# A change to a kernel

A Trainium2 kernel in Tile. Each change is traced through the code before it is run; then its result is given, and at the end why.

## The inputs

From the reference program:

~~~python
kernel_name = 'mk_adj_resnorm_d4_adj_512_45ee3c'
~~~

The reference program's inputs, by name, type and shape:

~~~text
x: float32 [2708, 512]
adj: float32 [2708, 2708]
L0_gnn_W: float32 [512, 512]
L0_gnn_b: float32 [512]
L1_gnn_W: float32 [512, 512]
L1_gnn_b: float32 [512]
L2_gnn_W_stack: float32 [2, 512, 1024]
L3_gnn_W: float32 [8, 512, 64]
L3_gnn_b: float32 [8, 64]
~~~

## The kernel

This version passes the check below. Parts that the changes do not touch are left out, as marked.

~~~python
from contextlib import ExitStack
import concourse.bass as bass
import concourse.tile as tile
from concourse import mybir
from concourse.masks import make_identity
from concourse._compat import with_exitstack
FP = mybir.dt.float32
FR = mybir.dt.float32r
BF = mybir.dt.bfloat16
I32 = mybir.dt.int32
U8 = mybir.dt.uint8
AF = mybir.ActivationFunctionType
# ... lines 13 to 16 left out
P = 128
N = 2708
D = 512
NB = 22
NP = NB * P
DC = D // P
BANK = 512
CH = [(0, 512), (512, 512), (1024, 512), (1536, 512), (2048, 384), (2432, 276)]
GROUPS = [(0, 4), (4, 8), (8, 12), (12, 16), (16, 19), (19, 22)]
# ... lines 26 to 29 left out
QUARTERS, QW = 4, P // 4
ONLY, REST = 2, 4
LISTS = QUARTERS * ONLY + REST
PAD = 16
PAIR = D + 2 * P
FAR = 4096
PAGES, WIDES = 87, 11
TWO = 3
# ... lines 38 to 67 left out
class Kernel:
    def __init__(self, ctx, tc, x_in, x_t, adj, adj_t, w0, b0, w1, b1, w2, w2_t, w3, b3, out):
# ... lines 70 to 76 left out
        self.small = ctx.enter_context(tc.tile_pool(name="small", bufs=4))
        scratch = ctx.enter_context(tc.tile_pool(name="scratch", bufs=1, space=DRAM))
# ... lines 79 to 103 left out
        self.turned = [
            [
                scratch.tile([P, DC, w], FP, tag=f"t{s}_{k}", name=f"t{s}_{k}")
                for k, (_, w) in enumerate(CH)
            ]
            for s in range(2)
# ... lines 110 to 136 left out
    def load_w(self, pool, src, width, name, bufs=1):
# ... lines 138 to 164 left out
        ps = pool.tile([P, DC, P], FP, tag="tr", name=f"tr_{name}")
# ... lines 166 to 169 left out
        ps = pool.tile([P, D], FP, tag="mm", name=f"mm_{name}")
# ... lines 171 to 175 left out
    def attention(self, before, after):
        nc, tc, small = self.nc, self.tc, self.small
        with ExitStack() as ctx:
# ... lines 179 to 182 left out
            rows, turned, wpool = pool("rows", 4), pool("turned", 3), pool("wpool", 1)
# ... lines 184 to 189 left out
            wst = gat.tile([P, DC, N], FP, tag="wst", name="wst")
# ... lines 191 to 256 left out
            def finish(i, acc, rden, last):
# ... lines 258 to 262 left out
                first = rows.tile([P, D], FP, tag="before", name=f"xb{i}", bufs=2)
# ... lines 264 to 268 left out
            for layer in range(2):
                w = self.load_w(wpool, self.w2[layer], 2 * D, f"w_2{layer}")
                for i in range(NB):
                    ps = self.transposed(ps_tr, x[i], f"x{i}")
                    xt = turned.tile([P, DC, P], FP, tag="t", name=f"xt{i}")
# ... lines 274 to 289 left out
    def general(self):
        nc, tc, small = self.nc, self.tc, self.small
        ones, ones_b, rdeg, dis = self.ones[:, 0:1], self.ones_b[:, 0:1], self.rdeg, self.dis
        def layer(number, source, weights, scale, bias, epilogue):
            with ExitStack() as ctx:
# ... lines 295 to 298 left out
                rows, turned = pool("g_rows", 4), pool("g_turned", 3)
# ... lines 300 to 308 left out
                for i in range(NB):
                    xt = turned.tile([P, DC, P], FP, tag="t", name=f"g_xt{i}")
# ... lines 311 to 316 left out
                def count(g, at):
                    some = ap.tile([P, NB, GW], BF, tag="some", name=f"some{g}", bufs=1)
# ... lines 319 to 323 left out
                    def rest():
                        for j in range(GW // P):
# ... lines 326 to 335 left out
                            nc.tensor.matmul(
                                ps[:, 1:2], part[:, bass.ts(j, P)], ones, start=True, stop=True
# ... lines 338 to 344 left out
                for g in range(NG):
                    at = ap.tile([P, NB, GW], FP, tag="at", name=f"g_at{number}_{g}")
                    nc.sync.dma_start(
                        at,
                        self.adj_t[:, bass.ts(g, GW)].rearrange("(c p) j -> p c j", p=P),
                    )
                    degrees = count(g, at) if number == 0 else None
                    for j in range(GW // P):
                        i = g * (GW // P) + j
                        acc = ps_acc.tile([P, D], FP, tag="acc", name=f"g_acc{number}_{i}")
                        for c in range(NB):
                            nc.tensor.matmul(
                                acc,
                                at[:, c, bass.ts(j, P)],
# ... lines 359 to 364 left out
                        r = rows.tile([P, D], FP, tag="row", name=f"g_r{number}_{i}")
                        o = rows.tile([P, D], FP, tag="o", name=f"g_o{number}_{i}")
# ... lines 367 to 385 left out
        given = [self.x_in[bass.ts(i, P), :] for i in range(NB)]
        layer(0, given, self.w0, None, self.b0, end0)
        layer(1, self.saved[0], self.w1, dis, self.b1, end1)
        self.attention(self.saved[1], self.saved[2])
        layer(3, self.saved[2], self.w3, None, self.b3, end3)
    def other_weights(self):
# ... lines 392 to 394 left out
        ):
            sums = self.small.tile([P, 2], FP, tag="bad_sum", name="bad_sum")
            total, some = sums[:, 0:1], sums[:, 1:2].bitcast(BF)[:, 0:1]
            nc.vector.tensor_reduce(total, self.bad, AX.X, ALU.add)
            nc.vector.tensor_scalar_min(some, total, 1.0)
            ps = ps_bad.tile([P, 1], FP, tag="bad", name="bad_ps")
            nc.tensor.matmul(ps, self.ones_b, some, start=True, stop=True)
            flag = self.small.tile([P, 1], I32, tag="flag", name="flag")
            nc.vector.tensor_scalar_min(flag, ps, 1.0)
        return nc.values_load(flag[0:1, 0:1])
def blocks_of(k):
    c0, cw = CH[k]
# ... lines 407 to 417 stand in the diff
    rest = [[QUARTERS * ONLY + t] for t in range(REST)]
    return rest + [[q * ONLY + t for q in range(QUARTERS)] for t in range(ONLY)]
def cost(columns):
    return 4 * columns / 2400
class Layer:
    def __init__(self, number, source, weights, bias):
        self.number, self.source, self.weights, self.bias = number, source, weights, bias
        self.hi, self.lo = [None] * NB, [None] * NB
        self.rows = [None] * NB
        self.acc, self.ht, self.done, self.part = {}, {}, {}, {}
# ... lines 428 to 430 left out
class Run:
    def __init__(self, *layers):
        self.layers, self.before, self.phase = layers, None, 0
        self.seq = [
            (ly, k, g) for ly in layers for k in range(len(CH)) for g in range(len(GROUPS))
        ]
class Fast:
# ... lines 438 to 441 left out
    def page(self, name, dtype=FP, shape=(P, BANK)):
        return self.pages.tile(list(shape), dtype, tag="page", name=name)
    def wide(self, name, shape=(P, D + P)):
        return self.wides.tile(list(shape), FP, tag="wide", name=name)
    def bank(self, half, name, shape=(P, BANK)):
        return self.banks[half % 2].tile(list(shape), FP, tag="bank", name=name)
    def run(self):
        kernel, nc = self.k, self.nc
        with ExitStack() as ctx:
# ... lines 451 to 455 left out
            self.banks = [pool(f"banks{h}", 4, space=PSUM) for h in range(2)]
            given = [kernel.x_in[bass.ts(i, P), :] for i in range(NB)]
            l0 = Layer(0, given, kernel.w0, kernel.b0)
            l1 = Layer(1, kernel.saved[0], kernel.w1, kernel.b1)
            l3 = Layer(3, kernel.saved[2], kernel.w3, kernel.b3)
            self.attention = attention = Attention(self)
            self.jobs, self.due, self.other, self.beats = [], None, 1, 0
            run = Run(l0, l1)
            for t in range(len(run.seq)):
                self.step(run, t)
            attention.project(attention.layers[0], 0)
            for g in range(3):
                self.ends(run, g)
                if g == 1:
                    attention.project(attention.layers[0], 1)
            run = Run(l3)
            run.seq = [(l3, k, g) for k in range(TWO) for g in range(4)]
            run.seq += [(l3, k, g) for g in (4, 5) for k in range(2)]
            run.seq += [(l3, k, g) for k in range(2, TWO) for g in (4, 5)]
            run.seq += [(l3, k, g) for k in range(TWO, len(CH)) for g in range(len(GROUPS))]
            attention.run(self.early(run))
            for j in range(*GROUPS[5]):
                l3.rows[j] = attention.made[j]
# ... lines 479 to 482 left out
            for some in (parts[:-1], parts[-1:]):
                made = []
                for i, n, ps in some:
                    made.append((i, n, self.combine(ly, k, len(made), i, n, ps)))
                self.finish(ly, k, made)
    def work(self, engine):
        while self.jobs:
            job = self.jobs[0][1]
            if self.due is None:
                self.due = next(job)
            if self.due != engine:
                return
            self.due = next(job, None)
            if self.due is not None:
                return
            self.jobs.pop(0)
    def beat(self):
        self.beats += 1
        if self.beats % 3 != 1:
            self.work(("DVE", "", "PE")[self.beats % 3])
    def packed(self, k):
        while self.jobs and self.jobs[0][0] <= k:
            self.work("PE")
            self.work("DVE")
    def early(self, run):
        seq = run.seq
        yield True
        self.load(*seq[0])
        self.load(*seq[1])
        yield True
        self.prepare(*seq[0])
        yield True
        for t in range(4 * TWO):
# ... lines 516 to 518 left out
            if t < 2:
                self.attention.need(GROUPS[t + 2][1] - 1)
# ... lines 521 to 523 left out
            if t == 4 * TWO - 1:
                self.attention.need(GROUPS[4][1] - 1)
                for j in range(*GROUPS[4]):
                    ly.rows[j] = self.attention.made[j]
# ... lines 528 to 530 left out
            for n, j in enumerate(range(*GROUPS[g])):
# ... lines 532 to 552 left out
        for _ in self.normalizing(mv, rows):
# ... lines 554 to 563 left out
    def few(self, half, name, n, columns, weights, moving):
        ps = self.bank(half, name)
        for c in range(DC):
            self.nc.tensor.matmul(
                ps[c * QW : c * QW + n, :columns], weights(c), moving(c), start=True, stop=True
            )
        return ps
    def total(self, dst, ps, n, columns):
        part = lambda c: ps[c * QW : c * QW + n, :columns]
        self.nc.vector.tensor_copy(dst, part(0))
        for c in range(1, DC):
            self.nc.vector.tensor_add(dst, dst, part(c))
# ... lines 576 to 590 left out
        nc, cw = self.nc, CH[k][1]
# ... lines 592 to 602 left out
        ly.w = []
# ... lines 604 to 607 left out
        ly.bt = self.page(f"bias{ly.number}")
# ... lines 609 to 614 left out
    def halve(self, ly, j):
        nc = self.nc
        hi = self.page(f"xh{ly.number}_{j}", FR)
        lo = self.page(f"xl{ly.number}_{j}", FR)
        s = self.k.dis[:, j : j + 1] if ly.number == 1 else 1.0
        x = ly.rows[j]
        if j == NB - 1:
            x, s = self.fold(ly, x, s)
            hi, lo = hi[:, :P], lo[:, :P]
        nc.scalar.activation(hi, x, AF.Copy, scale=s)
        nc.vector.scalar_tensor_tensor(lo, x, s, hi.bitcast(FP), ALU.mult, ALU.subtract)
        ly.hi[j], ly.lo[j], ly.rows[j] = hi, lo, None
# ... lines 627 to 637 left out
    def load(self, ly, k, g):
        c0, cw = CH[k]
# ... lines 640 to 643 left out
        if ly.number == 0:
            tiles = []
            for j in js:
# ... lines 647 to 655 left out
                few = self.k.adj_t[j * P : j * P + QW, c0 : c0 + cw]
                for d in range(DC):
                    self.nc.sync.dma_start(at[d * QW : (d + 1) * QW, :cw], few)
            ly.done["at", k, g] = tiles
# ... lines 660 to 664 left out
        if ly.number == 0 and g == (2 if k else 4):
            xt = [self.page(f"xt{k}_{c}") for c in range(DC)]
# ... lines 667 to 673 left out
        (j0, j1), cw = GROUPS[g], CH[k][1]
        at = self.page(f"at{ly.number}_{k}_{g}", U8, (P, DC, cw))
# ... lines 676 to 678 left out
    def prepare(self, ly, k, g, between=None, late=False):
        nc, (c0, cw) = self.nc, CH[k]
# ... lines 681 to 684 left out
        for j, at in zip(range(*GROUPS[g]), ats):
# ... lines 686 to 706 left out
        (c0, cw), (j0, j1) = CH[k], GROUPS[g]
# ... lines 708 to 723 left out
        for _ in self.examining:
            pass
    def examine(self, ly, k, g, ats):
        nc, cw = self.nc, CH[k][1]
# ... lines 728 to 757 left out
    def multiply(self, ly, k, g, only=None, ds=range(DC)):
        nc, cw = self.nc, CH[k][1]
        blocks = only or range(*GROUPS[g])
        two = ly.number == 3 and k < TWO
        starts, stops = ((0, 16), (15, NB - 2)) if two else ((0,), (NB - 2,))
        if blocks[0] in starts and 0 in ds:
# ... lines 764 to 766 left out
        if blocks[-1] == NB - 1:
            blocks = blocks[:-1]
            for x in (ly.hi, ly.lo) if 0 in ds else ():
                for d in range(DC):
                    few = slice(d * QW, (d + 1) * QW)
# ... lines 772 to 791 left out
        nc, cw = self.nc, CH[k][1]
        ly.both = both = self.page(f"both{k}", BF)
# ... lines 794 to 796 left out
    def degree_ends(self, ly, k):
        nc, cw, both = self.nc, CH[k][1], ly.both
        i0, n = CH[k][0] // P, len(blocks_of(k))
        ps = self.bank(k + 1, f"deg{k}")
# ... lines 801 to 816 left out
        xt = ly.done["xt", k]
# ... lines 818 to 820 left out
        for _ in self.rsqrt(self.k.dis[:, i0 : i0 + n], cnt, DEG_EPS):
# ... lines 822 to 824 left out
    def evict(self, ly, k):
        nc, cw = self.nc, CH[k][1]
        ly.ht[k] = ht = []
        xt = ly.done.pop(("xt", k), None)
# ... lines 829 to 843 left out
        for i, lo, n in sorted(blocks_of(k), key=lambda b: b[2] > QW):
# ... lines 845 to 867 left out
        for i, _, _ in blocks_of(k):
# ... lines 869 to 872 left out
        for i, _, n in blocks_of(k):
# ... lines 874 to 881 left out
    def sum(self, ly, i, n, ps):
# ... lines 883 to 887 left out
        if n <= QW:
            t = self.page(f"mm_sb{ly.number}_{i}")
            self.total(t[:n], ps, n, D)
# ... lines 891 to 902 left out
    def finish(self, ly, k, parts):
        nc, out = self.nc, []
        for i, n, x in parts:
# ... lines 906 to 908 left out
            out.append((i, o, n))
        self.normalize(ly.mv[k], [(x, o, n) for (_, n, x), (_, o, _) in zip(parts, out)])
        for i, o, n in out:
            if ly.number == 3:
                nc.sync.dma_start(self.k.out[i * P : i * P + n, :], o[:n])
            else:
                rows = n if ly.number else P
                nc.gpsimd.dma_start(self.k.saved[ly.number][i][:rows], o[:rows])
        return sorted(out, key=lambda b: b[0])
    def begin(self):
        nc, t = self.nc, self.page("begin", BF)
        nc.vector.memset(t, 1.0)
        ps = self.bank(0, "begin")
        for _ in range(7):
            nc.tensor.matmul(ps, t[:, :P], t[:, :BANK], start=True, stop=True)
    def before_products(self, run, t):
        seq = run.seq
        ly, k, g = seq[t]
        if t == 0:
            mixing = self.attention.mix(0)
            next(mixing)
            self.begin()
# ... lines 931 to 938 left out
        if ly.number == 0 and k == len(CH) - 1:
            if g < 4:
                for j in range(*GROUPS[g]):
                    self.load_rows(run.layers[1], j)
# ... lines 943 to 945 left out
        if t + 1 < len(seq) and seq[t + 1][0].number == ly.number:
            late = ly.number == 1 and (k, g) < (0, len(GROUPS) - 1)
            note = self.prepare(*seq[t + 1], late=late)
            if late:
                self.notes.append(note)
        if ly.number == 0 and g == len(GROUPS) - 2:
            self.degrees(ly, k)
        if t == 0:
            for _ in mixing:
                pass
    def step(self, run, t):
        ly, k, g = run.seq[t]
        self.other = (k + 1) % 2
# ... lines 959 to 966 stand in the diff
            next(ends)
            self.multiply(ly, k, g, ds=range(2, DC))
        else:
            self.multiply(ly, k, g)
        if g == len(GROUPS) - 1 and k in ly.begun:
            self.evict(ly, k)
        wide = CH[k][1] == BANK
        if run.before and run.phase in ((1, 3, 4, 5) if wide else (1, 5)):
            self.work("PE")
        if run.before:
            self.ends(run, run.phase)
            run.phase += 1
            if run.phase in ((3, 4, 5) if wide else (4,)):
                self.work("DVE")
# ... lines 981 to 986 left out
        if g == len(GROUPS) - 1:
            if ly.number == 3:
                self.biased(ly, k)
            if ly.number == 0:
                if k == len(CH) - 1:
                    note = self.prepare(
                        *run.seq[t + 1], between=lambda: next(ends), late=True
                    )
                else:
                    next(ends)
                next(ends)
# ... lines 998 to 1003 stand in the diff
                for _ in ends:
                    pass
                self.checked()
            run.before, run.phase = (ly, k), 0
# ... lines 1008 to 1013 stand in the diff
    def ends(self, run, g):
        nc, (ly, k) = self.nc, run.before
        if g == 0:
            run.parts = self.project(ly, k)
            run.x = []
            if ly.number == 1 and k == len(CH) - 1:
                self.beat()
        if g in (0, 1):
            for i, n, ps in run.parts[:2] if g == 0 else run.parts[2:]:
                run.x.append((i, n, self.combine(ly, k, len(run.x), i, n, ps)))
        if g == 1:
            run.o = self.finish(ly, k, run.x)
            if ly.number == 0 and k == len(CH) - 1:
                for i, o, _ in run.o:
                    run.layers[1].rows[i] = o
        if ly.number == 1 and g == 2:
            rows = [(o, n) for _, o, n in run.o]
            self.turn(rows, k, k, f"x2t{k}", self.k.turned[0][k], nc.gpsimd)
    def index(self, k):
        nc, kernel = self.nc, self.k
        i0, n, nq = CH[k][0] // P, len(blocks_of(k)), QUARTERS
        plan = self.page(f"plan{k}", BF, (P, 6, n, NB))
        names = ("some", "a", "b", "kept", "row", "which")
        tile_ = lambda name: plan[:, names.index(name), :, :]
        one, four = [P, n, NB], [P, n, nq, NB]
        flat = lambda t: t.rearrange("p n q j -> p (n q) j")
        def running(f):
            m = f.shape[1]
            for e in range(5):
                to = ups[1 + e % 2][:, :m, :]
                nc.vector.tensor_add(
                    to[:, :, PAD:], f[:, :, PAD:], f[:, :, PAD - 2**e : PAD + NB - 2**e]
                )
                f = to
            return f
        def ranks(name, f, up):
            ps = self.bank(self.other, f"{name}{k}", [P, f.shape[1], NB])
# ... lines 1051 to 1053 left out
        def over_quarters(to, a, b, f):
            nc.vector.tensor_add(a, f[:, :, 0, :], f[:, :, 1, :])
            nc.vector.tensor_add(b, f[:, :, 2, :], f[:, :, 3, :])
            nc.vector.tensor_add(to, a, b)
        yield "DVE"
# ... lines 1059 to 1064 left out
        some, a, b = (tile_(t) for t in ("some", "a", "b"))
# ... lines 1066 to 1069 left out
        nc.vector.tensor_mul(only4, f, a.unsqueeze(2).to_broadcast(four))
        up = running(only)
        yield "PE"
        rank = ranks("rank", only, up)
        yield "DVE"
        keep = self.page(f"keep{k}", BF, four)
# ... lines 1076 to 1080 left out
        place4 = self.page(f"place4{k}", FP, four)
# ... lines 1082 to 1124 left out
        sums, t = both_sums[:, :, : 2 * LISTS], both_sums[:, :, 2 * LISTS :]
        for q in range(n):
            rows, both = self.one_hot(i0 + q, row[:, q, :], which[:, q, :])
            if q == 0:
                examine()
            yield "PE"
            ps = self.bank(self.other, f"list{i0 + q}", (P, 2 * LISTS))
            for j in range(NB):
                nc.tensor.matmul(
                    ps,
                    rows[j // 8][:, j % 8, :],
# ... lines 1136 to 1139 left out
            nc.scalar.copy(sums[:, q, :], ps)
            yield "DVE"
        nc.vector.scalar_tensor_tensor(
            t, sums[:, :, LISTS:], float(P), sums[:, :, :LISTS], ALU.mult, ALU.add
        )
        nc.vector.tensor_scalar_add(kernel.givers[:, i0 : i0 + n, :], t, float(NP - 1))
    def one_hot(self, s, row, which):
        nc, kernel = self.nc, self.k
        rows = []
        for j0 in range(0, NB, 8):
            w = min(8, NB - j0)
            at_row = self.page(f"at_row{s}_{j0}", BF, (P, 8, P))
            nc.vector.tensor_tensor(
                at_row[:, :w, :],
                kernel.upto.unsqueeze(1).to_broadcast([P, w, P]),
                row[:, j0 : j0 + w].unsqueeze(2).to_broadcast([P, w, P]),
                ALU.is_equal,
            )
            rows.append(at_row)
        marks = self.page(f"marks{s}", BF, (P, NB, 3 * LISTS))
        hit, both = marks[:, :, 2 * LISTS :], marks[:, :, : 2 * LISTS]
        nc.vector.tensor_tensor(
            hit,
            kernel.upto[:, :LISTS].unsqueeze(1).to_broadcast([P, NB, LISTS]),
            which.unsqueeze(2).to_broadcast([P, NB, LISTS]),
# ... lines 1165 to 1167 left out
        nc.vector.tensor_mul(
            both[:, :, LISTS:], hit, kernel.block.unsqueeze(2).to_broadcast([P, NB, LISTS])
        )
        return rows, both
class Chunk:
    def __init__(self, ly, k):
        self.ly, self.k, self.cw = ly, k, CH[k][1]
        self.name = f"{ly.number}_{k}"
        self.blocks = blocks_of(k)
        self.s, self.masks, self.ends = {}, {}, []
        self.half = self.cw // 2
        self.seven = k in SEVEN
# ... lines 1180 to 1182 left out
        self.apart = 2 if self.seven else 1
        self.fetched, self.rden = [], None
        self.x, self.first = {}, {}
        self.rows = set()
        self.mv = None
        self.to_weigh = []
        for q, (i, _, _) in enumerate(self.blocks):
            ts = lists_of(i)
            self.to_weigh += [(q, t, t is ts[0], t is ts[-1]) for t in ts]
        self.to_fetch = [(q, t) for q, ts, _, _ in self.to_weigh for t in ts]
        self.first_fetch = self.to_fetch[0]
class AttentionLayer:
    def __init__(self, number, pairs):
# ... lines 1196 to 1201 stand in the diff
        self.f, self.k, self.nc = fast, fast.k, fast.nc
        self.page, self.bank = fast.page, fast.bank
        tc = self.k.tc
        self.scratch = self.k.ctx.enter_context(
            tc.tile_pool(name="pairs", bufs=1, space=DRAM)
        )
        self.pairs = [
            [
                self.scratch.tile([NP, 2 * PAIR + D], FP, tag=f"p{a}{b}", name=f"pairs{a}{b}")
# ... lines 1211 to 1214 left out
        self.mixed = self.scratch.tile([DC, P, D], FP, tag="mixed", name="mixed")
        self.quarter = [
            [
                self.scratch.tile(
                    [2, P, pairs_of(k)[0] * P], FP, tag=f"q{a}_{k}", name=f"quarter{a}_{k}"
# ... lines 1220 to 1224 left out
        self.sums = [
            [
                self.scratch.tile([3, P, 2, 2 * P], FP, tag=f"u{a}_{k}", name=f"sums{a}_{k}")
# ... lines 1228 to 1231 left out
        self.layers = [AttentionLayer(a, self.pairs[a]) for a in range(2)]
        self.clock, self.fetch_free, self.pending = 0.0, 0.0, []
        self.left = None
        self.to_soften = []
    def blank(self):
        t, n = self.page("blank"), NP - N
        self.nc.gpsimd.memset(t, 0.0)
        for pairs in (p for ly in self.pairs for p in ly):
            self.nc.sync.dma_start(
                pairs[N:, : 2 * PAIR + D].rearrange("j (r d) -> j r d", d=D),
                t[:n, :].unsqueeze(1).to_broadcast([n, (2 * PAIR + D) // D, D]),
            )
    def begin(self, step):
        if step == 0:
            self.load_w(self.layers[0])
        else:
            self.load_xt(self.layers[0], step - 1)
            if step == 2:
                self.load_xt(self.layers[0], 2)
    def mix(self, a):
        nc = self.nc
        w = [[self.page(f"wt{a}_{h}_{c}") for c in range(DC)] for h in range(2)]
        for c in range(DC):
            for h in range(2):
                nc.sync.dma_start(w[h][c], self.k.w2_t[a, h, bass.ts(c, P), :])
        yield True
        ps = [self.bank(1 - a, f"mix{a}_{m}") for m in range(DC)]
        def end(m):
            t = self.page(f"mixed{a}_{m}")
            nc.scalar.copy(t, ps[m])
            if a == 0:
                nc.sync.dma_start(self.mixed[m], t)
            else:
                self.layers[a].mixed.append(t)
        for e in range(DC):
            for c, m in [(e, m) for m in range(DC)] if a == 0 else [(c, e) for c in range(DC)]:
                nc.tensor.matmul(
                    ps[m], w[1][c][:, bass.ts(m, P)], w[0][c], start=(c == 0), stop=(c == DC - 1)
# ... lines 1270 to 1272 left out
            self.advance(DC * cost(D))
            yield True
        for m in range(DC) if a == 0 else ():
            end(m)
    def load_w(self, ly):
        for c in range(DC):
            t = self.page(f"w2_{ly.number}_{c}")
            self.nc.sync.dma_start(t, self.k.w2[ly.number, bass.ts(c, P), :D])
            ly.w.append(t)
            if ly.number == 0:
                t = self.page(f"mixed_{c}")
                self.nc.sync.dma_start(t, self.mixed[c])
                ly.mixed.append(t)
    def load_xt(self, ly, k):
        if k >= len(CH) or k in ly.xt:
            return
        ly.xt[k] = xt = []
        for c in range(DC):
            t = self.page(f"xt2_{ly.number}_{k}_{c}")
            self.nc.sync.dma_start(
                t[:, : CH[k][1]], self.k.turned[ly.number][k][:, c, :]
            )
            xt.append(t)
# ... lines 1296 to 1302 stand in the diff
        for m in range(DC):
            ps = self.bank(0, f"wst{a}_{k}_{m}")
            for c in range(DC):
                nc.tensor.matmul(
                    ps[:, :cw],
                    ly.mixed[c][:, bass.ts(m, P)],
                    xt[c][:, :cw],
                    start=(c == 0),
                    stop=(c == DC - 1),
                )
            t = self.page(f"wst_sb{a}_{k}_{m}")
            nc.scalar.copy(t[:, :cw], ps[:, :cw])
# ... lines 1315 to 1350 stand in the diff
        cut = lambda t, c0: t[:, c0 : c0 + wide * P]
        return (
            [cut(w[c], 0) for c in range(2)],
            [cut(w[c], h) for c in range(2)],
            [cut(w[2 + c], 0) for c in range(2)],
            [cut(w[2 + c], h) for c in range(2)],
        )
    def sum_weights(self, ly, k):
        nc, a = self.nc, ly.number
        wide = pairs_of(k)[0] * P
        a11, a21, a12, a22 = self.quarters(ly, k)
        names = ("s1", "s2", "s4")
        if k < STREAMED:
            ly.streamed[k] = [self.page(f"{n}_{a}_{k}", FP, (P, 2, wide)) for n in names]
            tiles = {
                n: [t[:, c, :] for c in range(2)] for n, t in zip(names, ly.streamed[k])
            }
        else:
            t = self.page(f"s12_{a}_{k}", FP, (P, 4, P))
            free = CH[k][1]
            tiles = {
                "s1": [t[:, c, :] for c in range(2)],
                "s2": [t[:, 2 + c, :] for c in range(2)],
                "s4": [ly.wst[k][c][:, free : free + P] for c in range(2)],
            }
        for c in range(2):
            nc.vector.tensor_add(tiles["s1"][c], a21[c], a22[c])
            nc.vector.tensor_sub(tiles["s2"][c], tiles["s1"][c], a11[c])
            nc.vector.tensor_sub(tiles["s4"][c], a12[c], tiles["s2"][c])
            nc.sync.dma_start(self.quarter[ly.number][k][c], a21[c])
        ly.sums[k] = {"a11": a11, "a12": a12, "a22": a22, "s3": a21, **tiles}
        ly.plain.add(k)
    def keep_sums(self, ly, k):
        for n, t in enumerate(ly.streamed[k]):
            self.nc.sync.dma_start(self.sums[ly.number][k][n], t)
    def load_sums(self, ly, k):
        for n, name in enumerate(("s1", "s2", "s4")):
            t = self.page(f"{name}_{ly.number}_{k}", FP, (P, 2, 2 * P))
            self.nc.sync.dma_start(t, self.sums[ly.number][k][n])
            ly.sums[k][name] = [t[:, c, :] for c in range(2)]
    def replace(self, ly, k):
        if k in ly.plain:
            ly.plain.remove(k)
            t = ly.sums[k]
            for c in range(2):
                self.nc.vector.tensor_sub(t["s3"][c], t["a11"][c], t["s3"][c])
    def restore(self, ly, k):
        for c in range(2):
            self.nc.sync.dma_start(ly.sums[k]["s3"][c], self.quarter[ly.number][k][c])
        del ly.sums[k]
        ly.plain.add(k)
    def sum_moving(self, ch):
        nc, h, cw = self.nc, ch.half, ch.cw
        b = [t[:, :h] for t in ch.xt], [t[:, h:cw] for t in ch.xt]
        for n in ("t1", "t2", "t4"):
            t = self.page(f"{n}_{ch.name}", FP, (P, 2, h))
            ch.part[n] = [t[:, c, :] for c in range(2)]
        for c in range(2):
            t1, t2, t4 = (ch.part[n][c] for n in ("t1", "t2", "t4"))
            nc.vector.tensor_sub(t1, b[1][c], b[0][c])
            nc.vector.tensor_sub(t2, b[1][2 + c], t1)
            nc.vector.tensor_sub(t4, b[0][2 + c], t2)
        ch.part["b11"], ch.part["b21"], ch.part["b22"] = b[0][:2], b[0][2:], b[1][2:]
    def replace_moving(self, ch):
        h, cw = ch.half, ch.cw
# ... lines 1416 to 1432 stand in the diff
                t["sums"][w][c][:, bass.ts(b, P)],
                ch.part[x][c],
                start=(start and c == 0),
                stop=(c == 1),
                skip_group_check=not start,
            )
        self.advance(2 * cost(ch.half))
    def pair_steps(self, ch):
        nc, h, cw = self.nc, ch.half, ch.cw
        pairs = [(k, b) for k in range(len(CH)) for b in range(pairs_of(k)[0])]
        blocks = lambda p: [CH[p[0]][0] // P + p[1] + i * pairs_of(p[0])[0] for i in range(2)]
        groups = [p[0] for p in pairs if p[0] < STREAMED and p[1] == 0]
        following = ch.k + 1 in SEVEN
        def begin(n, p):
            name = f"{ch.name}_{p[0]}_{p[1]}"
            t = {"n": n, "b": p[1], "sums": dict(ch.ly.sums[p[0]]), "j": blocks(p), "name": name}
            t["y"] = self.bank(0, f"spy{name}")
            for i, j in zip(("s", "r"), t["j"]):
                t[i] = ch.s[j] = self.page(f"s{ch.name}_{j}")
            return t
        def ahead(t):
            self.product(ch, t, 2, t["y"][:, :h], start=True)
            self.product(ch, t, 5, t["y"][:, h:cw], start=True)
            nc.scalar.copy(t["r"][:, h:cw], t["y"][:, h:cw])
        def one(t):
            t["x"] = self.bank(t["n"] % 3 // 2, f"spx{t['name']}")[:, :h]
            self.product(ch, t, 1, t["x"], start=True)
            nc.scalar.copy(t["s"][:, :h], t["x"])
        def six(t):
            self.product(ch, t, 3, t["y"][:, h:cw])
            self.product(ch, t, 6, t["x"])
            nc.scalar.copy(t["s"][:, h:cw], t["x"])
        def seven(t):
            self.product(ch, t, 7, t["x"])
            t["v"] = self.page(f"v{t['name']}")
            nc.scalar.copy(t["v"][:, :h], t["x"])
        def four(t):
            self.product(ch, t, 4, t["x"])
            nc.scalar.copy(t["r"][:, :h], t["x"])
            ch.complete.append(t["j"][1])
        def first_block(t):
            nc.vector.tensor_add(t["s"][:, :cw], t["s"][:, :cw], t["y"][:, :cw])
            ch.complete.append(t["j"][0])
# ... lines 1476 to 1478 left out
        for n, p in enumerate(pairs):
# ... lines 1480 to 1482 left out
            t = begin(n, p)
# ... lines 1484 to 1486 left out
            yield "mid"
            one(t)
            if older:
                four(older)
            if ch.k and p[1] == 0 and p[0] + 1 in groups:
                self.load_sums(ch.ly, p[0] + 1)
            if following and p == pairs[-2]:
                self.load_sums(ch.ly, 0)
            yield "end"
            if old:
                seven(old)
            yield "mid"
# ... lines 1499 to 1509 left out
        self.left = rest
        yield "end"
    def load_moving(self, ch):
        ch.xt = []
# ... lines 1514 to 1519 left out
    def scores(self, ch, j):
        nc, n, cw = self.nc, rows_of(j), ch.cw
        kc = next(k for k in range(len(CH)) if j * P < CH[k][0] + CH[k][1])
        lo = j * P - CH[kc][0]
        s = self.page(f"s{ch.name}_{j}")
        ch.s[j] = s
        wst, name = ch.ly.wst[kc], f"sp{ch.name}_{j}"
# ... lines 1527 to 1536 left out
        ps = self.bank(0, name)
# ... lines 1538 to 1549 left out
        cw = ch.cw
# ... lines 1551 to 1569 left out
        ps = self.bank(1, f"tr_top{ch.name}", (P, DC, P))
        for q, (_, lo, n) in enumerate(ch.blocks):
            nc.tensor.transpose(ps[:n, q, :], ch.top[:, lo : lo + n], self.k.ident)
        mx = self.f.small.tile([P, DC], FP, tag="mx", name=f"mx{ch.name}")
        ch.wide = self.page(f"wide{ch.name}", FP, (P, DC, P))
# ... lines 1575 to 1585 left out
        ps = self.bank(1, f"tr_mx{ch.name}")
        for q, (_, lo, n) in enumerate(ch.blocks):
# ... lines 1588 to 1601 left out
    def soften(self, ch):
        nc, v, cw = self.nc, ch.softened, ch.cw
# ... lines 1604 to 1630 left out
        to = ch.ly.pairs[ch.k % 2][j * P : j * P + n, :]
# ... lines 1632 to 1645 left out
        ps = self.bank(1, f"den{ch.name}", (P, DC))
        for q, (_, lo, w) in enumerate(ch.blocks):
# ... lines 1648 to 1657 left out
    def fetch(self, ch):
        q, t = ch.to_fetch.pop(0)
        g = self.f.wide(f"g{ch.name}_{q}_{t}")
        i, _, w = ch.blocks[q]
# ... lines 1662 to 1664 left out
        first, width = (D + P + h * QW, D + P - h * QW) if q % 2 else (0, D + (h + 1) * QW)
# ... lines 1666 to 1672 left out
        begin = max(self.fetch_free, self.clock + (FIRST_LANDS if (q, t) == ch.first_fetch else 0))
# ... lines 1674 to 1679 left out
        i, _, w = ch.blocks[q]
# ... lines 1681 to 1691 left out
    def advance(self, us):
        self.clock += us
        while self.pending and self.pending[0][0] <= self.clock:
            self.pending.pop(0)[1]()
# ... lines 1696 to 1698 left out
    def weigh(self, wait=False):
# ... lines 1700 to 1704 left out
        q, ts, first, last = ch.to_weigh[0]
        if len(ch.fetched) < len(ts):
            return False
        if ch.fetched[len(ts) - 1][1] > self.clock and not wait:
# ... lines 1709 to 1719 left out
        for h, g in enumerate(gs):
            lo, m = (0, w) if len(gs) == 1 else (h * QW, QW)
# ... lines 1722 to 1736 left out
        nc, (i, _, w) = self.nc, ch.blocks[q]
# ... lines 1738 to 1762 left out
    def normalize(self, ch):
        work = self.f.normalizing(ch.mv, [(r, r, w) for r, w in ch.ends])
# ... lines 1765 to 1774 left out
        f.other = 1
# ... lines 1776 to 1783 left out
        for ly in self.layers:
# ... lines 1785 to 1804 left out
        for what in self.pair_steps(ch):
# ... lines 1806 to 1809 left out
    def layer(self, ly, chunks, fill):
# ... lines 1811 to 1866 left out
        done = self.clock + (2 if ly.number == 0 else 4)
# ... lines 1868 to 1877 left out
        for _ in fill:
# ... lines 1879 to 1888 left out
        ly = self.layers[1]
# ... lines 1890 to 1923 left out
    kernel = Kernel(ctx, tc, x_in, x_t, adj, adj_t, w0, b0, w1, b1, w2, w2_t, w3, b3, out)
# ... lines 1925 to 1929 left out
):
# ... lines 1931 to 1951 left out
    for name, a in given.items():
        a = np.ascontiguousarray(a)
        arrays[f"in_{name}"] = a
        args.append(
            nc.dram_tensor(
# ... lines 1957 to 1959 left out
    args.append(nc.dram_tensor("out", (N, D), FP, kind="ExternalOutput").ap())
# ... lines 1961 to 1964 left out
~~~

## The check

Each version is built for the chip and then run in the instruction-level simulator with its race detector on. The run must end, and the outputs must be finite and agree with the reference within bounds. A version can fail by a data race, a semaphore race, a deadlock, NaN or inf, wrong values, a read of memory that it has not written, or a refusal by the build. The simulator fills memory that was never written with NaN and refuses most reads of bytes that still belong to an earlier tile. Tile gives a tile its slot at its first write; tiles of one tag take their slots in the order in which the code first writes them, while other ready work may be reordered; a deadlock over slots is found when the kernel is built.

## Change 1, to the kernel above

~~~diff
--- before.py
+++ after.py
@@ -407,11 +407,26 @@
     return [(c0 // P + q, q * P, min(P, cw - q * P)) for q in range(-(-cw // P))]
 def pairs_of(k):
     return {4: (1, P), 5: (1, P)}.get(k, (2, 2 * P))
+PRODUCTS = {
+    1: ("a11", "b11"),
+    2: ("a12", "b21"),
+    3: ("s4", "b22"),
+    4: ("a22", "t4"),
+    5: ("s1", "t1"),
+    6: ("s2", "t2"),
+    7: ("s3", "t3"),
+}
+ORDERS = {
+    4: "1A 1B 2A 2B 5A 6A 5B 6B 7A 3A 7B 4A 3B 4B",
+    3: "1A 2A 5A D0 6A D1 D2 7A 3A D3 4A",
+    2: "1A 2A 5A 6A F 7A 3A 4A",
+}
 STREAMED = 4
 FIRST_LANDS = 16
 SOFT = NB + 2 * 2
 ALONE = 18
 SEVEN = [0, 1]
+PROJECTED = [0]
 def lists_of(i):
     if rows_of(i) <= QW:
         return [[QUARTERS * ONLY]] + [[t] for t in range(ONLY)]
@@ -959,8 +974,8 @@
         self.before_products(run, t)
         if ly.number == 0 and (k, g) == (1, 0):
             self.attention.blank()
-        if ly.number == 1 and k == len(CH) - 1 and g in (2, 3, 4):
-            self.attention.begin(g - 2)
+        if ly.number == 1 and k == len(CH) - 1 and g in (1, 2, 3):
+            self.attention.begin(g - 1)
         if ly.number == 0 and g == len(GROUPS) - 1:
             self.multiply(ly, k, g, ds=range(2))
             ends = self.degree_ends(ly, k)
@@ -998,6 +1013,11 @@
             while run.before and run.phase < 2:
                 self.ends(run, run.phase)
                 run.phase += 1
+            if ly.number == 1 and k == len(CH) - 1 and self.attention.layers[0].seven:
+                self.attention.sum_xt(self.attention.layers[0], 0)
+                sums = self.attention.sum_sides(self.attention.layers[0])
+                next(sums)
+                next(sums)
             if k in ly.acc:
                 self.evict(ly, k)
             if ly.number == 0:
@@ -1008,6 +1028,9 @@
             if ly.number == 0 and k == len(CH) - 1:
                 note()
                 self.load_weights(run.layers[1])
+            if ly.number == 1 and k == len(CH) - 1 and self.attention.layers[0].seven:
+                for _ in sums:
+                    pass
             if ly.number == 1:
                 self.jobs.append((k, self.index(k)))
                 self.work("DVE")
@@ -1196,6 +1219,8 @@
         self.number, self.pairs = number, pairs
         self.w, self.mixed, self.xt, self.wst = [], [], {}, {}
         self.sums, self.streamed, self.plain = {}, {}, set()
+        self.seven = number in PROJECTED
+        self.mix_sums, self.w_sums, self.xt_sums = {}, {}, {}
 class Attention:
     AHEAD = WIDES - 1
     def __init__(self, fast):
@@ -1296,7 +1321,161 @@
     def project(self, ly, k):
         for _ in self.project_steps(ly, k):
             self.f.beat()
+    def four(self, tiles, h, w):
+        return [[t[:, c0 : c0 + w] for t in tiles[f : f + 2]] for f in (0, 2) for c0 in (0, h)]
+    def sum_sides(self, ly):
+        yield from self.sum_side(ly, "mixed", ly.mixed, ly.mix_sums)
+        yield from self.sum_side(ly, "w", ly.w, ly.w_sums)
+    def sum_side(self, ly, name, tiles, a):
+        nc, h = self.nc, D // 2
+        m11, m12, m21, m22 = self.four(tiles, h, h)
+        a["a11"], a["a12"], a["a22"] = m11, m21, m22
+        for n in ("s1", "s2", "s3", "s4"):
+            t = self.page(f"{n}{name}{ly.number}", FP, (P, 2, h))
+            a[n] = [t[:, c, :] for c in range(2)]
+        for c in range(2):
+            nc.vector.tensor_add(a["s1"][c], m12[c], m22[c])
+        for c in range(2):
+            nc.vector.tensor_sub(a["s2"][c], a["s1"][c], m11[c])
+        yield True
+        for c in range(2):
+            nc.vector.tensor_sub(a["s3"][c], m11[c], m12[c])
+        for c in range(2):
+            nc.vector.tensor_sub(a["s4"][c], m21[c], a["s2"][c])
+        yield True
+    def sum_xt(self, ly, k):
+        if k >= len(CH):
+            return
+        nc, (wide, h) = self.nc, pairs_of(k)
+        w = wide * P
+        b11, b12, b21, b22 = self.four(ly.xt[k], h, w)
+        names = ("t1", "t2", "t4", "t3")
+        b = {}
+        if wide == 2:
+            for n in names[:3]:
+                t = self.page(f"{n}x{ly.number}_{k}", FP, (P, 2, w))
+                b[n] = [t[:, c, :] for c in range(2)]
+            b["t3"] = b12
+        else:
+            for two in (names[:2], names[2:]):
+                t = self.page(f"{two[0]}x{ly.number}_{k}", FP, (P, 4, w))
+                for i, n in enumerate(two):
+                    b[n] = [t[:, 2 * i + c, :] for c in range(2)]
+        for c in range(2):
+            nc.vector.tensor_sub(b["t1"][c], b12[c], b11[c])
+        for c in range(2):
+            nc.vector.tensor_sub(b["t2"][c], b22[c], b["t1"][c])
+        for c in range(2):
+            nc.vector.tensor_sub(b["t3"][c], b22[c], b12[c])
+        for c in range(2):
+            nc.vector.tensor_sub(b["t4"][c], b21[c], b["t2"][c])
+        b["b11"], b["b21"], b["b22"] = b11, b21, b22
+        ly.xt_sums[k] = b
+    def seventh(self, t, n):
+        nc, h = self.nc, D // 2
+        if n == 1:
+            t["x"] = self.bank(0, f"{t['name']}x")[:, :h]
+        if n == 2:
+            t["y"] = self.bank(0, f"{t['name']}y")
+        x, y = t["x"], t.get("y")
+        out = x if n in (1, 6, 7, 4) else y[:, :h] if n == 2 else y[:, h:]
+        a, b = (t[side][q] for side, q in zip(("a", "b_sums"), PRODUCTS[n]))
+        still, moved = (b, a) if t["turned"] else (a, b)
+        start = n in (1, 2, 5)
+        for c in range(2):
+            nc.tensor.matmul(
+                out,
+                still[c][:, bass.ts(t["b"], P)],
+                moved[c],
+                start=(start and c == 0),
+                stop=(c == 1),
+                skip_group_check=not start,
+            )
+        self.advance(2 * cost(h))
+        f, g = t["to"]
+        if t["turned"]:
+            to = {1: f[:, :h], 6: g[:, :h], 4: f[:, h:], 5: g[:, h:]}
+        else:
+            to = {1: f[:, :h], 6: f[:, h:], 4: g[:, :h], 5: g[:, h:]}
+        if n == 7:
+            v = self.page(f"{t['name']}v")
+            t["v"] = to[7] = v[:, :h]
+        if n in to:
+            nc.scalar.copy(to[n], out)
+        if n == 3 and t["turned"]:
+            nc.vector.tensor_add(f[:, :h], f[:, :h], y[:, :h])
+            nc.vector.tensor_add(g[:, :h], g[:, :h], y[:, h:])
+        elif n == 3:
+            nc.vector.tensor_add(f, f, y)
+        if n == 4:
+            nc.vector.tensor_add(g[:, h:], g[:, h:], t["v"])
+    def store_z(self, ly, i, n, z):
+        for b in range(2):
+            rows = ly.pairs[b][i * P : i * P + n, :]
+            self.nc.sync.dma_start(
+                bass.AP(rows.tensor, rows.offset, [rows.ap[0], (PAIR, 3), (1, D)]),
+                z[:n].unsqueeze(1).to_broadcast([n, 3, D]),
+            )
     def project_steps(self, ly, k):
+        nc, a, cw = self.nc, ly.number, CH[k][1]
+        xt = ly.xt[k]
+        if ly.seven and cw == BANK:
+            ly.wst[k] = [self.page(f"wst_sb{a}_{k}_{m}") for m in range(DC)]
+            pairs = [
+                {
+                    "name": f"wst{a}_{k}_{b}",
+                    "b": b,
+                    "to": (ly.wst[k][b], ly.wst[k][2 + b]),
+                    "turned": False,
+                }
+                for b in range(2)
+            ]
+            yield from self.in_turn(pairs, ly.mix_sums, ly.xt_sums[k])
+        else:
+            yield from self.direct_wst(ly, k)
+        self.sum_weights(ly, k)
+        if not ly.seven:
+            yield from self.direct_z(ly, k, blocks_of(k))
+            return
+        wide, h = pairs_of(k)
+        first = CH[k][0] // P
+        pairs = []
+        for b in range(wide):
+            blocks = [first + b, first + b + h // P]
+            to = [self.page(f"z_sb{a}_{i}") for i in blocks]
+            pairs.append(
+                {
+                    "name": f"z{a}_{k}_{b}",
+                    "b": b,
+                    "to": to,
+                    "turned": True,
+                    "blocks": blocks,
+                }
+            )
+        yield from self.in_turn(pairs, ly.w_sums, ly.xt_sums[k], ly, k)
+    def in_turn(self, pairs, a, b, ly=None, k=None):
+        nc = self.nc
+        for t in pairs:
+            t["a"], t["b_sums"] = a, b
+        left = blocks_of(k)[2 * len(pairs) :] if ly else []
+        order = ORDERS[2 * len(pairs) + len(left) if not left or left[0][2] == P else 2].split()
+        done = 0
+        for n, what in enumerate(order):
+            if what == "F":
+                self.direct_z_block(ly, k, *left[0])
+            elif what[0] == "D":
+                self.direct_z_block(ly, k, *left[0], cs=[int(what[1])])
+            else:
+                t = pairs["AB".index(what[1])]
+                self.seventh(t, int(what[0]))
+                if what[0] == "4" and ly:
+                    for i, z in zip(t["blocks"], t["to"]):
+                        self.store_z(ly, i, P, z)
+            if n == len(order) - 4 and ly:
+                self.sum_xt(ly, k + 1)
+            if n % 4 == 3 or n == len(order) - 1:
+                yield True
+    def direct_wst(self, ly, k):
         nc, a, cw = self.nc, ly.number, CH[k][1]
         xt = ly.xt[k]
         ly.wst[k] = []
@@ -1315,36 +1494,37 @@
             ly.wst[k].append(t)
             self.advance(DC * cost(cw))
             yield True
-        self.sum_weights(ly, k)
-        for i, lo, n in blocks_of(k):
-            z = self.page(f"z_sb{a}_{i}")
-            if n <= QW:
-                ps = self.f.few(
-                    0, f"z{a}_{i}", n, D, lambda c: xt[c][:, lo : lo + n], lambda c: ly.w[c]
-                )
-                self.f.total(z[:n], ps, n, D)
-            else:
-                ps = self.bank(0, f"z{a}_{i}")
-            for c in range(DC if n > QW else 0):
-                nc.tensor.matmul(
-                    ps[:n],
-                    xt[c][:, lo : lo + n],
-                    ly.w[c],
-                    start=(c == 0),
-                    stop=(c == DC - 1),
-                )
-            if n > QW and a == 0:
-                nc.scalar.copy(z[:n], ps[:n])
-            elif n > QW:
-                nc.vector.tensor_copy(z[:n], ps[:n])
-            for b in range(2):
-                rows = ly.pairs[b][i * P : i * P + n, :]
-                nc.sync.dma_start(
-                    bass.AP(rows.tensor, rows.offset, [rows.ap[0], (PAIR, 3), (1, D)]),
-                    z[:n].unsqueeze(1).to_broadcast([n, 3, D]),
-                )
-            self.advance((DC if n > QW else 1) * cost(D))
+    def direct_z(self, ly, k, blocks):
+        for b in blocks:
+            self.direct_z_block(ly, k, *b)
             yield True
+    def direct_z_block(self, ly, k, i, lo, n, cs=range(DC)):
+        nc, a, xt = self.nc, ly.number, ly.xt[k]
+        if n <= QW:
+            ps = self.f.few(
+                0, f"z{a}_{i}", n, D, lambda c: xt[c][:, lo : lo + n], lambda c: ly.w[c]
+            )
+        elif 0 in cs:
+            ly.z_bank = self.bank(0, f"z{a}_{i}")
+        for c in cs if n > QW else ():
+            nc.tensor.matmul(
+                ly.z_bank[:n],
+                xt[c][:, lo : lo + n],
+                ly.w[c],
+                start=(c == 0),
+                stop=(c == DC - 1),
+            )
+        self.advance((len(cs) if n > QW else 1) * cost(D))
+        if n > QW and DC - 1 not in cs:
+            return
+        z = self.page(f"z_sb{a}_{i}")
+        if n <= QW:
+            self.f.total(z[:n], ps, n, D)
+        elif a == 0:
+            nc.scalar.copy(z[:n], ly.z_bank[:n])
+        else:
+            nc.vector.tensor_copy(z[:n], ly.z_bank[:n])
+        self.store_z(ly, i, n, z)
     def quarters(self, ly, k):
         wide, h = pairs_of(k)
         w = ly.wst[k]
@@ -1416,17 +1596,8 @@
         ch.part["t3"] = [ch.xt[c][:, h:cw] for c in range(2)]
         for c in range(2):
             self.nc.vector.tensor_sub(ch.part["t3"][c], ch.part["b22"][c], ch.part["t3"][c])
-    PRODUCTS = {
-        1: ("a11", "b11"),
-        2: ("a12", "b21"),
-        3: ("s4", "b22"),
-        4: ("a22", "t4"),
-        5: ("s1", "t1"),
-        6: ("s2", "t2"),
-        7: ("s3", "t3"),
-    }
     def product(self, ch, t, n, out, start=False):
-        b, (w, x) = t["b"], self.PRODUCTS[n]
+        b, (w, x) = t["b"], PRODUCTS[n]
         for c in range(2):
             self.nc.tensor.matmul(
                 out,
~~~

### Trace

1. The diff, hunk by hunk.
- Module level: `PRODUCTS` moves out of the class; `ORDERS` and `PROJECTED = [0]` are new.
- `step`: `attention.begin` runs at g = 1, 2, 3 of layer 1's last chunk, not 2, 3, 4. At the end of that chunk `sum_xt(...,0)` and two `next(sums)` run; the rest of `sums` runs after the evict. Tag "page", on DVE.
- `AttentionLayer`: `seven`, `mix_sums`, `w_sums`, `xt_sums`.
- `Attention`: `four`, `sum_side`, `sum_xt`, `seventh`, `store_z`, `in_turn`. These use tag "page" and PSUM half 0.
- `project_steps` splits into a seven-product path and the direct path. The z loop becomes `direct_z_block`.
- `product` reads the global `PRODUCTS`.

2. Do the left-side quadrants match the product table? With D = 512, h = 256, `four` gives tiles 0:2 cols 0:256, tiles 0:2 cols 256:512, then tiles 2:4 likewise. Contraction runs over tiles and output rows over columns. So m12 is A21 and m21 is A12, and `a["a11"], a["a12"], a["a22"] = m11, m21, m22` is right. s1 = A21+A22, s2 = s1-A11, s3 = A11-A21, s4 = A12-s2. These are the Winograd sums.

3. Is the right side consistent? b12 is tiles 0:2, second column half, which is B12. t1 = B12-B11, t2 = B22-t1, t3 = B22-B12, t4 = B21-t2. For wide == 2, t3 is written over b12. Its last raw reader is t1, earlier in code; the t3 subtract reads and writes the same element. For k = 0..3 all four blocks lie in pairs and wst also goes by the sums, so no printed line of the projection reads raw b12 later. For k = 4, 5 t3 has its own bytes: `(P, 4, 128)` fp32 is 2048 bytes, one page. `direct_wst` and the leftover z blocks read intact xt.

4. The accumulation for wst, pair A. Product 1 starts x and f[:, :h] = P1. Product 2 starts y[:, :h]; product 5 starts y[:, h:] and g[:, h:] = P5. Product 6 adds to x: f[:, h:] = P1+P6. Product 7 gives v = P1+P6+P7. Product 3 adds to y[:, h:], then f += y: C11 = P1+P2, C12 = P1+P6+P5+P3. Product 4 gives g[:, :h] = C21, then g[:, h:] += v gives C22. All four match. f, g are wst[b], wst[2+b], the right row blocks.

5. Does the second start in y's bank spoil product 2? The Trainium skill's PSUM page says a `first_mm` matmul clears the bits of its whole bank over the written quadrants and keeps the data. Both matmuls of product 2 precede product 5 in each order, and y[:, :h] is never accumulated afterwards. Product 3 goes to y[:, h:], whose bits product 5 set. x is alone in its bank. PE writes land in issue order, and Tile orders the ACT and DVE reads of the same tiles.

6. The turned form for z. `still` is the xt side at block b, 128 columns; `moved` is the w side, 256 wide, so out is [128, 256]. Transposed, C12 belongs to g[:, :h] and C21 to f[:, h:]. The map `{1: f[:, :h], 6: g[:, :h], 4: f[:, h:], 5: g[:, h:]}` and the two adds at n == 3 give f = [C11, C21], g = [C12, C22]. Blocks for k = 0: (0, 2), (1, 3). For k = 4: first 16, h//P = 1, so (16, 17), leftover 18. For k = 5: (19, 20), leftover (21, 256, 20).

7. Order selection. Two pairs, no leftovers: 4. k = 4: 2+1 = 3, with D0..D3 covering c = 0..3. k = 5: leftover width 20 is not P, so key 2 and F. For wst, `ly=None` short-circuits `blocks_of(None)`. `direct_z_block` with cs = [0] opens the bank, with [3] stops, copies and stores; the earlier ones return before making z. z, v, f and g are fully written before any full read.

8. PSUM slots in half 0: four. Key 4 holds xA, xB, yA, yB together, exactly four. A beat at a yield can run an index job, which takes `self.bank(self.other, ...)`. After layer 1's k = 5, `self.other = (5+1)%2 = 0`, the same half. Does a fifth bank deadlock? Suppose `ranks` is called at z's n = 3 and the job's DVE part, which writes page `keep`, at n = 7. v's page, written at 7A, must come after `keep` in tag order, and `keep` may wait for the rank bank. xA is then stuck behind v. yA, however, is freed by 3A and its adds, which need only x-independent PSUM plus the copies of products 1 and 6 into f and g, already in code. The matmul 7A itself needs no v page. Other ready work may be reordered, so yA frees, the rank bank is taken, and `keep` and v follow. There is no closed cycle in the printed lines. List banks are milder still: the following `one_hot` pages do not read that bank.

9. Does each v free its pair? vA's copy waits for 7A only; vB's at index 10 likewise. A DVE beat at wst's n = 11 comes after both. Half 0 drains before the next pair set without waiting on a later-coded tile.

10. Page pressure (87 slots). Before the products of g = 1 in layer 1's last chunk, group 0's hi and lo (8 pages) have had their last use and `load_w` takes 8. At g = 2, 8 more are dead and 4 are taken; at g = 3, 8 are dead and 8 are taken. The hi/lo plus loads stay at or below 44, the level of the earlier chunks. The sums add 3+4+4 after all hi/lo products. Late in projection: 8 weights, 8 sums, 24 wst, 12 streamed plus 2, one or two xt chunks, xt sums and a few z and v, roughly 70. That fits by this rough count; chunk loads and overlap with layer 3 are in omitted lines.

11. Who writes the reads? `sum_xt(0)` needs xt[0], loaded at g = 2. xt[1], xt[2] are loaded at g = 3 from `turned[0]`, stored at earlier chunks' phase 2 and tracked by Tile. `mixed` was stored at t = 0. `sum_xt(ly, k + 1)` in project(0) reads xt[1], and in project(1) xt[2], both present. For k = 2 and up, xt[k+1] must have been loaded in omitted lines; those lines are not printed, and no fault is shown.

12. Operand legality. DVE adds take one PSUM input, y; the other is SBUF. The seven-product matmul outputs are 1 KiB inside a bank. No GpSimd operand touches PSUM. All inputs start at partition 0, so no quadrant mismatch. `direct_z_block` keeps n = 20 on `few`, with `total` reading its parts as before.

13. Weighing. The algebra, both layouts and the orders close. The riskiest new access is the job's bank taken in half 0 while four are live, closed by product 3 releasing y without v. Second is xt[k+1] for k ≥ 2, dependent on an unseen load. Slot deadlock leads what could go wrong. The forecast is a pass.

Verdict before the run: it passes the check (chance of passing: 75 in 100).

### Result

The version deadlocked.

~~~text
DeadlockException: Deadlock detected!
Tile list10_6136 (needed by I-6137, InstMatmult from kernel.py::54) is waiting for a slot of tag 'bank' of pool 'banks0' (bufs=4); all of that tag's slots are held by wst0_0_0x_6110, wst0_0_0y_6118, wst0_0_1x_6114, wst0_0_1y_6121.
If the tiles on a line above must be live at the same time, raise bufs= for their tag or give some of them another tag.
  line 2132, in kernel: with tile.TileContext(nc) as tc:
~~~

## Trying a fix

`list10`, a bank of `index(2)`, finds the four slots of `banks0` held by `wst0_0_0x`, `wst0_0_0y`, `wst0_0_1x` and `wst0_0_1y`. Layer 1's last step has k = 5 and leaves `self.other` at 0. `in_turn` yields after eight products (6B); the tile numbers fit this beat. Product 4 still needs both x banks, product 3 both y banks, so none is released in code before `list10` is requested. Step 8 relied on a later 3A to free y; the run refutes that. The four-at-once order of `ORDERS` set it off. The job banks must use the other half until the second projection ends. One assignment before the first projection does so and keeps the seven products.

~~~diff
--- before.py
+++ after.py
@@ -479,4 +479,5 @@
             for t in range(len(run.seq)):
                 self.step(run, t)
+            self.other = 1
             attention.project(attention.layers[0], 0)
             for g in range(3):
~~~

The projections keep their four banks in half 0, and jobs reached by their beats now ask half 1, which the last evict should have emptied. The three parts of chunk 5, likely also in half 1, plus one job bank make four, which just fits. Risks are a second live job bank there, and unseen calls in the attention that interleave later four-bank projections with half 0, or page pressure. A pass is more likely than not. Chance of passing: 71 in 100.

The patched version passed the check.

The pass confirms that moving the job's banks to `banks1` removes this deadlock; the patched version was not run on a chip. It cures the fault and keeps the seven products and their order. The half of chunk 5's parts was guessed at left-out lines. "The job banks must use the other half" is too strong: finishing pair A before B in `ORDERS[4]` would hold two banks, but gives up the change's interleaving.

## Why change 1 failed

A wait for a slot is safe in code order when a holder's last use is written before the request. Here every last use is written after it, and permission to reorder promises no rescue. A tag's slots are handed out in the order of first writes; the message does not say what kept products 7A and 3A from going ahead of the request. Before the change the projection loops opened one bank at a time, and its reader stood in code before the next yield.

On a chip. The build stops while the instructions are being ordered, so no program exists and nothing reaches a chip.

The trace in hindsight. Step 8 went wrong. It found the half, the four live banks and the job's fifth request, then closed the case with "Other ready work may be reordered, so yA frees, the rank bank is taken". That treated a permission as a guarantee. It also followed `ranks`, and dismissed the real tile with "List banks are milder still", arguing from pages when the shortage was of banks.

The printed code showed enough for doubt: `ORDERS[4]`, `if n % 4 == 3`, `self.bank(self.other, f"list{i0 + q}", (P, 2 * LISTS))`, `self.other = (k + 1) % 2` and four slots per half. Step 9's "Half 0 drains before the next pair set" named only a DVE beat at n = 11 and left out a bank that a job can take at a yield inside the set. Step 13 ranked this risk first, yet repeated the same closure.

To carry over. When a change keeps slots of a tag open across a yield, list each tile that a job run at that yield takes from the same tag and pool, check that they fit in `bufs` together with the open ones, and do not count on later-coded work overtaking a request to free a slot.
